# A change to a kernel

A Trainium2 kernel in Tile for eight cores. Each change is traced through the code before it is run; then its result is given, and at the end why.

## The inputs

From the reference program:

~~~python
kernel_name = 'mk_adj_resnorm_d2_adj_r2_16832d'
~~~

The reference program's inputs, by name, type and shape, before any split over the cores:

~~~text
x: bfloat16 [8, 1024, 64]
adj: bfloat16 [1024, 1024]
L0_gnn_H: bfloat16 [1024, 64]
L0_gnn_W: bfloat16 [64, 64]
L0_gnn_W_ind: bfloat16 [64, 64]
L0_gnn_a_node: bfloat16 [64]
L0_gnn_a_gn: bfloat16 [64]
L0_gnn_a_ge: bfloat16 [64]
L0_gnn_fcW: bfloat16 [64, 128]
L0_gnn_fcb: bfloat16 [128]
L0_gnn_av: bfloat16 [128]
L1_gnn_Wh: bfloat16 [8, 64, 128]
L1_gnn_bh: bfloat16 [8, 128]
L1_gnn_W_out: bfloat16 [1024, 64]
L1_gnn_b_out: bfloat16 [64]
~~~

## The kernel

This version passes the check below. Parts that the changes do not touch are left out, as marked.

~~~python
from concourse import mybir
import concourse.bass as bass
F32 = mybir.dt.float32
BF = mybir.dt.bfloat16
U16 = mybir.dt.uint16
I16 = mybir.dt.int16
ALU = mybir.AluOpType
ACT = mybir.ActivationFunctionType
AX = mybir.AxisListType
N = 1024
T = 8
F = 64
E = 64
NHEAD = 8
HID = 128
NPAIR = 6
EPS = 1e-5
BIG = 2.0 ** 100
def input_shard_spec():
    return {"x": (("core_a", "core_b", "hbm"), None, None)}
def kernel(tc, ins, outs):
    nc = tc.nc
# ... lines 23 to 25 left out
    with contextlib.ExitStack() as es:
        cp = es.enter_context(tc.sbuf_pool(name="const", bufs=1))
        l0 = contextlib.ExitStack()
        lp = l0.enter_context(tc.sbuf_pool(name="l0", bufs=1))
        wp = l0.enter_context(tc.sbuf_pool(name="l0work", bufs=2))
        p0 = l0.enter_context(tc.psum_pool(name="p0", bufs=1))
        def big(dt=F32):
            return p0.tile([128, N], dt, name="S", bufs=2)
        def bank(shape=(128, 512), dt=F32):
            return p0.tile(list(shape), dt, name="b", bufs=2)
        def turned():
            return p0.tile([128, N], BF, name="t", bufs=2)
        ok = cp.tile([128, NHEAD + 6, T], F32, name="ok")
        mine = cp.tile([128, T * 64], BF, name="mine")
        every = [cp.tile([128, 8, T * 32], BF, name=f"every{c}") for c in range(2)]
        ld, la = nc.sync.dma_start, nc.scalar.dma_start
        Hn = lp.tile([128, T, E], BF, name="Hn")
        ld(out=Hn[:], in_=ins["L0_gnn_H"][:, :].rearrange("(p t) e -> p t e", t=T))
        xn = lp.tile([128, T, F], BF, name="xn")
        la(out=xn[:], in_=ins["x"][0, :, :].rearrange("(p t) f -> p t f", t=T))
        WW = lp.tile([64, 128], BF, name="WW")
        ld(out=WW[:, 0:64], in_=ins["L0_gnn_W"][:, :])
        r3 = lp.tile([3, 64], BF, name="r3")
# ... lines 49 to 51 left out
        adjT = cp.tile([128, T, N], BF, name="adjT")
# ... lines 53 to 55 left out
        r2 = lp.tile([2, HID], BF, name="r2")
        ld(out=r2[0:1, :], in_=ins["L0_gnn_fcb"][:].rearrange("(o p) -> o p", o=1))
        ld(out=r2[1:2, :], in_=ins["L0_gnn_av"][:].rearrange("(o p) -> o p", o=1))
        fcW = cp.tile([64, HID], BF, name="fcW")
        ld(out=fcW[:], in_=ins["L0_gnn_fcW"][:, :])
        WhP = cp.tile([128, 4, HID], BF, name="WhP")
        for a in range(2):
            ld(out=WhP[64 * a:64 * a + 64, :, :], in_=ins["L1_gnn_Wh"][a::2, :, :].rearrange("j f d -> f j d"))
        bhr = cp.tile([NHEAD, HID], BF, name="bhr")
        ld(out=bhr[:], in_=ins["L1_gnn_bh"][:, :])
        Wo = cp.tile([128, NHEAD, 64], BF, name="Wo")
        ld(out=Wo[:], in_=ins["L1_gnn_W_out"][:, :].rearrange("(h d) c -> d h c", d=128))
        bo = cp.tile([128, 64], BF, name="bo")
        ld(out=bo[:], in_=ins["L1_gnn_b_out"][:].partition_broadcast(128))
        ident = cp.tile([128, 128], BF, name="ident")
# ... lines 71 to 73 left out
        nident = cp.tile([128, 128], BF, name="nident")
        g.tensor_scalar(out=nident[:], in0=ident[:], scalar1=-BIG, scalar2=None, op0=ALU.mult)
        iok = lp.tile([128, 512], I16, name="iok")
        g.iota(iok[:], pattern=[[1, 512]], base=0, channel_multiplier=0)
        stri = lp.tile([128, 128], BF, name="stri")
# ... lines 79 to 81 left out
        p1 = lp.tile([128, 1], F32, name="p1")
        g.iota(p1[:], pattern=[[0, 1]], base=1, channel_multiplier=1, allow_small_or_imprecise_dtypes=True)
        r0 = lp.tile([128, T + 1], F32, name="r0")
        v.memset(r0[:], 0.0)
        zer = lp.tile([128, T * E], BF, name="zer")
        v.memset(zer[:], 0.0)
        ones = cp.tile([128, 128], BF, name="ones")
        v.memset(ones[:], 1.0)
        neg1 = lp.tile([128, 1], F32, name="neg1")
        g.memset(neg1[:], -1.0)
        eps = cp.tile([128, 1], F32, name="eps")
        g.memset(eps[:], EPS)
        warm = cp.tile([128, 1], F32, name="warm")
        def warm_table(func, after):
            s.activation(out=warm[:], in_=after, func=func)
        hn = cp.tile([128, T, 65], BF, name="hn")
        g.memset(hn[:, :, 64:65], 1.0)
        xin = lp.tile([128, T, 65], BF, name="xin")
        xa = cp.tile([128, T, 65], BF, name="xa")
        g.memset(xa[:, :, 64:65], 1.0)
        selD = cp.tile([128, 4, 128], BF, name="selD")
# ... lines 103 to 106 left out
        sel = cp.tile([128, 4], BF, name="sel")
# ... lines 108 to 111 left out
        YT = cp.tile([128, NHEAD, N], BF, name="YT")
# ... lines 113 to 115 left out
        def bankb():
            return bank((128, N), BF)
        def transposes(dst, src_of_t, rows, r0=0):
            for t in range(T):
                pe.transpose(dst[r0:r0 + rows, t * 128:(t + 1) * 128], src_of_t(t), ident[:])
        def halves(ps, c):
            return ps[:].rearrange("p (q c) -> p q c", q=2)[:, :, 0:4 * c].rearrange("p q (t f) -> p q t f", t=4)
        def by_half(ap):
            return ap.rearrange("p (q t) f -> p q t f", q=2)
        m1 = lp.tile([128, T * E], BF, name="m1")
        v.tensor_scalar(out=m1[:], in0=Hn[:].rearrange("p t e -> p (t e)"), scalar1=0.0, scalar2=None, op0=ALU.is_gt)
        negn = lp.tile([128, T, E], BF, name="negn")
        v.tensor_scalar(out=negn[:].rearrange("p t e -> p (t e)"), in0=m1[:], scalar1=1.0, scalar2=BIG, op0=ALU.subtract, op1=ALU.mult)
        cs = lp.tile([128, T, E], F32, name="cs")
        v.tensor_tensor_scan(out=cs[:].rearrange("p t e -> p (t e)"), data0=m1[:], data1=zer[:], initial=0.0, op0=ALU.add, op1=ALU.add)
        v.tensor_copy(out=r0[:, 1:T + 1], in_=cs[:, :, E - 1])
        deg = lp.tile([128, T], BF, name="deg")
        v.tensor_tensor(out=deg[:], in0=r0[:, 1:T + 1], in1=r0[:, 0:T], op=ALU.subtract)
        ps = bank()
        pe.matmul(ps[:, 0:T], lhsT=stri[:], rhs=deg[:], start=True, stop=True)
        hd = lp.tile([128, T], F32, name="hd")
        v.tensor_scalar(out=hd[:], in0=deg[:], scalar1=0.5, scalar2=-0.5, op0=ALU.mult, op1=ALU.add)
        cen = lp.tile([128, T], F32, name="cen")
        v.scalar_tensor_tensor(out=cen[:], in0=ps[:, 0:T], scalar=-1.0, in1=hd[:], op0=ALU.mult, op1=ALU.subtract)
        pad = lp.tile([128, T], F32, name="pad")
        v.tensor_tensor(out=pad[:], in0=ps[:, 0:T], in1=r0[:, 0:T], op=ALU.subtract)
        ps = bankb()
        transposes(ps, lambda t: xn[:, t, :], 64)
        xT = lp.tile([64, N], BF, name="xT")
        s.copy(out=xT[:], in_=ps[0:64, :])
        xTn = lp.tile([64, N], BF, name="xTn")
        s.copy(out=xTn[:].rearrange("f (p t) -> f t p", t=T), in_=ps[0:64, :].rearrange("f (t p) -> f t p", t=T))
        ps = bankb()
        pe.transpose(ps[0:64, 0:64], WW[:, 0:64], ident[0:64, 0:64])
        pe.transpose(ps[0:64, 64:67], r3[:], ident[0:3, 0:3])
        WT = cp.tile([64, 67], BF, name="WT")
        s.copy(out=WT[:], in_=ps[0:64, 0:67])
        ps = bank()
        pe.matmul(ps[0:64, 0:2], lhsT=WT[:, 0:64], rhs=WT[:, 64:66], start=True, stop=True)
        W3 = lp.tile([64, 66], BF, name="W3")
        g.tensor_copy(out=W3[:, 0:64], in_=WW[:, 0:64])
        s.copy(out=W3[:, 64:66], in_=ps[0:64, 0:2])
        ps = big()
# ... lines 159 to 161 left out
        ps = bank()
        for t in range(T):
            pe.matmul(ps[:, t * 64:(t + 1) * 64], lhsT=xTn[:, t * 128:(t + 1) * 128], rhs=WW[:, 64:128], start=(t == 0), stop=True, skip_group_check=True)
        s.copy(out=xin[:, :, 0:64], in_=ps[:].rearrange("p (t f) -> p t f", t=T))
        sl = lp.tile([128, T], F32, name="sl")
        v.tensor_copy(out=sl[:].rearrange("p (q t) -> p q t", q=2), in_=hp[:, :, :, 64])
        v.scalar_tensor_tensor(out=sl[:], in0=sl[:], scalar=0.2, in1=sl[:], op0=ALU.mult, op1=ALU.max)
        lg = lp.tile([128, T, E], F32, name="lg")
        v.tensor_tensor(out=lg[:], in0=negn[:], in1=sl[:].unsqueeze(2).to_broadcast([128, T, E]), op=ALU.add)
        mt = lp.tile([128, E], BF, name="mt")
        v.tensor_reduce(out=mt[:], in_=lg[:].rearrange("p t e -> p e t"), axis=AX.X, op=ALU.max)
        s.copy(out=by_half(hn[:, :, 0:64]), in_=hp[:, :, :, 0:64])
        tn = cp.tile([128, T, 4], BF, name="tn")
        v.tensor_copy(out=by_half(tn[:, :, 2:3]), in_=hp[:, :, :, 65:66])
        v.tensor_tensor(out=by_half(tn[:, :, 3:4]), in0=hp[:, :, :, 65:66], in1=by_half(tn[:, :, 2:3]), op=ALU.subtract)
        ps = bankb()
        pe.transpose(ps[0:64, 0:128], mt[:], ident[:])
        mx = lp.tile([64, 1], F32, name="mx")
        v.tensor_reduce(out=mx[:], in_=ps[0:64, 0:128], axis=AX.X, op=ALU.max)
        dg = lp.tile([64, 64], BF, name="dg")
        v.tensor_scalar(out=dg[:], in0=ident[0:64, 0:64], scalar1=mx[:], scalar2=None, op0=ALU.mult)
        ps = bank()
# ... lines 184 to 186 left out
        al = lp.tile([128, T, E], BF, name="al")
        s.activation(out=al[:], in_=lg[:], func=ACT.Exp)
        ps = bank()
# ... lines 190 to 192 left out
        rZe = lp.tile([128, 1], F32, name="rZe")
        v.reciprocal(out=rZe[:], in_=ps[:, 64:65])
        agg = cp.tile([128, 64], BF, name="agg")
        v.tensor_scalar(out=agg[:], in0=ps[:, 0:64], scalar1=rZe[:], scalar2=None, op0=ALU.mult)
        ps = bankb()
        pe.transpose(ps[0:64, 0:128], agg[:], ident[:])
        agT = cp.tile([64, 128], BF, name="agT")
# ... lines 200 to 202 left out
        fcbav = cp.tile([128, 2], F32, name="fcbav")
        s.copy(out=fcbav[:], in_=ps2[:, 0:2])
        fcb16 = cp.tile([128, 2], BF, name="fcb16")
        s.copy(out=fcb16[:], in_=ps2[:, 0:2])
        avr = lp.tile([128, 128], BF, name="avr")
        g.tensor_copy(out=avr[:], in_=fcbav[:, 1:2].to_broadcast([128, 128]))
        ea = lp.tile([64, 64], F32, name="ea")
        s.activation(out=ea[:], in_=agT[:, 0:64], func=ACT.Exp)
        v.tensor_scalar(out=ea[:], in0=ea[:], scalar1=1.0, scalar2=-1.0, op0=ALU.min, op1=ALU.add)
        heT = lp.tile([64, 2, 64], BF, name="heT")
        v.tensor_tensor(out=heT[:], in0=ea[:].unsqueeze(1).to_broadcast([64, 2, 64]), in1=agT[:].rearrange("p (a e) -> p a e", a=2), op=ALU.max)
        ps = bank()
        pe.matmul(ps[:, 0:128], lhsT=fcW[:], rhs=heT[:].rearrange("p a e -> p (a e)"), start=True, stop=True)
        the = lp.tile([128, 128], BF, name="the")
        s.activation(out=the[:], in_=ps[:, 0:128], func=ACT.Tanh, bias=fcbav[:, 0:1])
        ps = bank()
# ... lines 219 to 221 left out
        te = lp.tile([128, 2, 2], BF, name="te")
        v.tensor_copy(out=te[:, :, 0], in_=ps[:, 64:66])
        v.tensor_tensor(out=te[:, :, 1], in0=ps[:, 64:66], in1=te[:, :, 0], op=ALU.subtract)
        l2 = cp.tile([128, T, E], F32, name="l2")
        v.tensor_tensor(out=l2[:], in0=negn[:], in1=ps[:, 0:64].unsqueeze(1).to_broadcast([128, T, E]), op=ALU.add)
        m2 = cp.tile([128, T], F32, name="m2")
# ... lines 228 to 230 left out
        def blockdiag(name, src, c, scale=1.0, bias=0.0):
            bd = lp.tile([128, 2, c], BF, name=name)
            g.memset(bd[:], 0.0)
            for a in range(2):
                g.tensor_scalar(out=bd[64 * a:64 * a + 64, a, :], in0=src[64 * a:64 * a + 64, :], scalar1=scale, scalar2=bias,
                                op0=ALU.mult, op1=ALU.add)
            return bd
# ... lines 238 to 240 left out
        NQ = 4 * T
        v.tensor_scalar(out=ok[:, NHEAD + 1, :], in0=deg[:], scalar1=1.0, scalar2=None, op0=ALU.is_ge)
        room = lp.tile([128, T], F32, name="room")
        v.tensor_tensor(out=room[:], in0=hd[:], in1=cen[:], op=ALU.subtract)
        v.tensor_scalar(out=ok[:, NHEAD + 2, :], in0=room[:], scalar1=511.0, scalar2=None, op0=ALU.is_le)
        SEL = lp.tile([128, T, 512], BF, name="SEL")
        for t in range(T):
            ab = wp.tile([128, 512], BF, name="ab")
            s.activation(out=ab[:], in_=iok[:], func=ACT.Abs, bias=cen[:, t:t + 1])
            v.tensor_scalar(out=SEL[:, t, :], in0=ab[:], scalar1=hd[:, t:t + 1], scalar2=None, op0=ALU.is_le)
        SNT = lp.tile([128, NQ, 128], BF, name="SNT")
# ... lines 252 to 254 left out
        ipv = halves(ip, 65)
# ... lines 256 to 261 left out
        pm = lp.tile([128, 4, T, E], BF, name="pm")
        for j in range(4):
            v.tensor_scalar(out=pm[:, j, :, :], in0=cs[:], scalar1=-128.0 * j, scalar2=None, op0=ALU.add)
        SET = lp.tile([128, NQ, E], BF, name="SET")
# ... lines 266 to 271 left out
        SEE = lp.tile([128, NQ // 2, 128], BF, name="SEE")
# ... lines 273 to 278 left out
        def gather_n(dst, q, rhs, start, stop):
            pe.matmul(dst, lhsT=SEL[:, q // 4, (q % 4) * 128:(q % 4 + 1) * 128], rhs=rhs, start=start, stop=stop, skip_group_check=True)
        def gather_e(dst, q, table, start, stop):
            pe.matmul(dst, lhsT=SEE[:, q // 2, :], rhs=table[:], start=start, stop=stop, skip_group_check=True)
        mask = cp.tile([128, T, N], BF, name="mask")
        ps = bank()
        pe.matmul(ps[:, 0:1], lhsT=fcW[:], rhs=ones[0:64, 0:1], start=True, stop=True)
        fcb2 = cp.tile([128, 2], F32, name="fcb2")
        g.tensor_copy(out=fcb2[:, 0:1], in_=fcbav[:, 0:1])
        v.tensor_tensor(out=fcb2[:, 1:2], in0=fcbav[:, 0:1], in1=ps[:, 0:1], op=ALU.subtract)
        rdg = lp.tile([128, 2, 2, 4], F32, name="rdg")
        pr = cp.tile([128, 2, T, 64], BF, name="pr")
        prT = lp.tile([64, 2, N], BF, name="prT")
        c2 = cp.tile([128, 2, T], F32, name="c2")
        def pair_score(k, src, slot_t, slot_f, slot_s):
            v.reciprocal(out=rdg[:, k, :, :], in_=rdg[:, k, :, :])
            pt_ = slot_t()
            pf = slot_f()
            sc = slot_s()
            th = wp.tile([128, N], BF, name="th")
            for c in range(2):
                v.tensor_tensor(out=pr[:, k, 4 * c:4 * c + 4, :], in0=src[:, c, :, 0:64], in1=rdg[:, k, c, :].unsqueeze(2).to_broadcast([128, 4, 64]), op=ALU.mult)
                for t in range(4 * c, 4 * c + 4):
                    pe.transpose(pt_[0:64, t * 128:(t + 1) * 128], pr[:, k, t, :], ident[:])
                cs_ = slice(c * 512, (c + 1) * 512)
                (v.tensor_copy if k else s.copy)(out=prT[:, k, cs_], in_=pt_[0:64, cs_])
                pe.matmul(pf[:, cs_], lhsT=fcW[:], rhs=prT[:, k, cs_], start=True, stop=True)
                s.activation(out=th[:, cs_], in_=pf[:, cs_], func=ACT.Tanh, bias=fcb2[:, k:k + 1])
            for t in range(T):
                pe.matmul(sc[:, t:t + 1], lhsT=th[:, t * 128:(t + 1) * 128], rhs=fcb16[:, 1:2], start=(t == 0), stop=(t == T - 1), skip_group_check=True)
            return sc
        v.tensor_scalar(out=rdg[:, 0, :, :], in0=ipv[:, :, :, 64], scalar1=1.0, scalar2=None, op0=ALU.max)
        sc = pair_score(0, ipv, lambda: big()[:].bitcast(BF), big, lambda: big()[:, 0:T])
        v.tensor_copy(out=c2[:, 0, :], in_=sc[:, 0:T])
        xi = cp.tile([128, T, 64], F32, name="xi")
        g.tensor_tensor(out=xi[:], in0=xn[:], in1=pr[:, 0, :, :], op=ALU.add)
        wps = bank((128, NQ, 4))
        for q in range(0, NQ, 2):
            for k in range(2):
                gather_n(wps[:, q + k, :], q + k, tn[:, q // 4, :], q + k == 0, False)
            gather_e(wps[:, q:q + 2, :], q, bte, False, q == NQ - 2)
        wl = lp.tile([128, NQ, 4], F32, name="wl")
        v.tensor_copy(out=wl[:], in_=wps[:])
        wb = lp.tile([128, NQ, 2], F32, name="wb")
        wlv = wl[:].rearrange("p q (a b) -> p q a b", a=2)
        v.tensor_tensor(out=wb[:], in0=wlv[:, :, :, 0], in1=wlv[:, :, :, 1], op=ALU.add)
        be = lp.tile([128, NQ], F32, name="be")
        s.activation(out=be[:], in_=wb[:, :, 1], func=ACT.Tanh, scale=0.5)
        w = lp.tile([128, NQ], F32, name="w")
        s.activation(out=w[:], in_=wb[:, :, 0], func=ACT.Exp)
        v.tensor_scalar(out=be[:], in0=be[:], scalar1=0.5, scalar2=0.5, op0=ALU.mult, op1=ALU.add)
        WU = lp.tile([128, NQ, 65], BF, name="WU")
        g.tensor_copy(out=WU[:, :, 64], in_=w[:])
        gp = big()
        gpv = halves(gp, 65)
        CH = 8
        for q0 in range(0, NQ, CH):
            d = bank((128, CH, 64))
            z = turned()[:].bitcast(F32).rearrange("p (k f) -> p k f", k=CH)
            for k in range(0, CH, 2):
                for kk in range(2):
                    gather_n(d[:, k + kk, :], q0 + k + kk, hn[:, (q0 + k) // 4, 0:64], k + kk == 0, False)
                gather_e(d[:, k:k + 2, :], q0 + k, baggm, False, k == CH - 2)
            for k in range(0, CH, 2):
                gather_e(z[:, k:k + 2, :], q0 + k, bagp, k == 0, False)
            tt = wp.tile([128, CH, 64], BF, name="tt")
            v.tensor_tensor(out=tt[:], in0=d[:], in1=be[:, q0:q0 + CH].unsqueeze(2).to_broadcast([128, CH, 64]), op=ALU.mult)
            pe.matmul(z.rearrange("p a f -> p (a f)"), lhsT=ident[:], rhs=tt[:].rearrange("p a f -> p (a f)"), start=False, stop=True, skip_group_check=True)
            ez = wp.tile([128, CH, 64], BF, name="ez")
            s.activation(out=ez[:], in_=z, func=ACT.Exp, bias=neg1[:])
            u = wp.tile([128, CH, 64], BF, name="u")
            v.scalar_tensor_tensor(out=u[:], in0=ez[:], scalar=1.0, in1=z, op0=ALU.min, op1=ALU.max)
            g.tensor_tensor(out=WU[:, q0:q0 + CH, 0:64], in0=u[:], in1=w[:, q0:q0 + CH].unsqueeze(2).to_broadcast([128, CH, 64]), op=ALU.mult)
            for q in range(q0, q0 + CH):
                t = q // 4
                pe.matmul(gpv[:, t // 4, t % 4, :], lhsT=SNT[:, q, :], rhs=WU[:, q, :], start=(q % 16 == 0), stop=(q % 4 == 3), skip_group_check=True)
        acol = cp.tile([128, 2, T], F32, name="acol")
        junk2 = cp.tile([128, N], BF, name="junk2")
        def column(name, src, value):
            col = cp.tile([128, 1], F32, name=name)
            v.tensor_scalar(out=col[:], in0=src, scalar1=0.0, scalar2=value, op0=ALU.mult, op1=ALU.add)
            return col
        def count_ones(i, one):
            v.tensor_scalar(out=junk2[:], in0=adjT[:, i, :], scalar1=one[:], scalar2=None, op0=ALU.is_equal, op1=ALU.add, accum_out=acol[:, 0, i:i + 1])
        one = column("one0", wb[:, 0, 0:1], 1.0)
        for i in range(4):
            count_ones(i, one)
        ps = bankb()
        for j in range(4):
            pe.transpose(ps[:, j * 128:(j + 1) * 128], WhP[:, j, :], ident[:])
        pe.transpose(ps[:, 512:512 + NHEAD], bhr[:], ident[0:NHEAD, 0:NHEAD])
        WhT = cp.tile([128, NHEAD, 64], BF, name="WhT")
        s.copy(out=WhT[:].rearrange("p h f -> p (h f)"), in_=ps[:, 0:512])
        bhT = cp.tile([128, NHEAD], F32, name="bhT")
        v.tensor_copy(out=bhT[:], in_=ps[:, 512:512 + NHEAD])
        bhb = cp.tile([128, NHEAD, 128], BF, name="bhb")
        s.copy(out=bhb[:], in_=bhT[:].unsqueeze(2).to_broadcast([128, NHEAD, 128]))
        ps = bank()
        for h in range(NHEAD):
            pe.matmul(ps[0:64, h * 64:(h + 1) * 64], lhsT=WhT[:, h, :], rhs=WhT[:, h, :], start=True, stop=True)
        G = cp.tile([64, NHEAD, 64], BF, name="G")
        s.copy(out=G[:], in_=ps[0:64, :].rearrange("p (h f) -> p h f", h=NHEAD))
        ps = bank()
        for j in range(4):
            pe.matmul(ps[:, j * 128:(j + 1) * 128], lhsT=WhT[:, 2 * j:2 * j + 2, :].rearrange("p a f -> p (a f)"),
                      rhs=Wo[:, 2 * j:2 * j + 2, :].rearrange("p a f -> p (a f)"), start=True, stop=True)
        WWP = cp.tile([128, 4, 64], BF, name="WWP")
# ... lines 386 to 388 left out
        ps = bank()
        for h in range(NHEAD):
            pe.matmul(ps[:, 0:64], lhsT=bhb[:, h, :], rhs=Wo[:, h, :], start=(h == 0), stop=(h == NHEAD - 1))
        bWo = cp.tile([128, 64], F32, name="bWo")
        s.activation(out=bWo[:], in_=ps[:, 0:64], func=ACT.Copy, scale=0.01)
        v.tensor_copy(out=rdg[:, 1, :, :], in_=gpv[:, :, :, 64])
        sc = pair_score(1, gpv, bankb, big, lambda: bank())
        dif = lp.tile([128, T, 64], F32, name="dif")
        v.scalar_tensor_tensor(out=dif[:], in0=pr[:, 1, :, :], scalar=-1.0, in1=pr[:, 0, :, :], op0=ALU.add, op1=ALU.subtract)
        cg = lp.tile([128, T], F32, name="cg")
        v.tensor_tensor(out=cg[:], in0=sc[:, 0:T], in1=c2[:, 0, :], op=ALU.subtract)
        s.activation(out=cg[:], in_=cg[:], func=ACT.Tanh, scale=0.5)
        v.tensor_scalar(out=cg[:], in0=cg[:], scalar1=0.5, scalar2=0.5, op0=ALU.mult, op1=ALU.add)
        warm_table(ACT.Sqrt, cg[:, 0:1])
        v.tensor_tensor(out=dif[:], in0=dif[:], in1=cg[:].unsqueeze(2).to_broadcast([128, T, 64]), op=ALU.mult)
        v.tensor_tensor(out=dif[:], in0=dif[:], in1=xi[:], op=ALU.add)
        def layernorm(src, wp):
            st = wp.tile([128, T, 6], F32, name="lnst")
            mv = wp.tile([128, T, 2], F32, name="lnmv")
            for t in range(T):
                v.bn_stats(out=st[:, t, :], in_=src[:, t, :])
            for t in range(T):
                v.bn_aggr(out=mv[:, t, :], in_=st[:, t, :])
            rs = wp.tile([128, T], F32, name="lnrs")
            s.activation(out=rs[:], in_=mv[:, :, 1], func=ACT.Sqrt, bias=eps[:])
            v.reciprocal(out=rs[:], in_=rs[:])
            return mv, rs
        def normed(eng, dst, src, mv, rs, dup=1):
            for t in range(T):
                eng.tensor_scalar(out=dst(t), in0=src[:, t:t + 1, :].to_broadcast([128, dup, 64]), scalar1=mv[:, t, 0:1], scalar2=rs[:, t:t + 1],
                                  op0=ALU.subtract, op1=ALU.mult)
        xd = cp.tile([128, T, 2, 64], BF, name="xd")
        mv, rs = layernorm(dif, lp)
        g.tensor_scalar(out=ok[:, NHEAD + 3, :], in0=mv[:, :, 1], scalar1=0.0, scalar2=None, op0=ALU.is_gt)
        nb = lp.tile([128, T], F32, name="nb")
# ... lines 424 to 438 left out
        def big(dt=F32):
            return psS.tile([128, N], dt, name="S")
        def acc():
            return psA.tile([128, N], F32, name="A")
        pb = tail.enter_context(tc.sbuf_pool(name="ptile", bufs=1, reuse_waits="tile"))
        rZ = cp.tile([128, NHEAD + 1, T], F32, name="rZ")
        pe_order = tail.enter_context(tc.manual_schedule(engines={mybir.EngineType.PE, mybir.EngineType.Pool}))
        warm_table(ACT.Exp, xd[:, T - 1, 0, 0:1])
        XD = pb.tile([128, N], BF, name="XD")
        XE = [pb.tile([128, N], BF, name=f"xe{k}") for k in range(2)]
        XO = [pb.tile([128, N], BF, name=f"xo{k}") for k in range(2)]
        HC = [slice(0, 512), slice(512, 1024)]
        def natural(ap):
            return ap.rearrange("f (p t) -> f t p", t=T)
        def ours(ap):
            return ap.rearrange("f (t p) -> f t p", t=T)
        y0 = big()
        D0 = acc()
        pd0 = pb.tile([128, N], BF, name="pd0")
        XDn = XD[:].rearrange("f (p t) -> f t p", t=T)
        for c in range(2):
            ps = big(BF)
            for t in range(4 * c, 4 * c + 4):
                pe.transpose(ps[:, t * 128:(t + 1) * 128], xd[:, t, :, :].rearrange("p a f -> p (a f)"), ident[:])
            v.tensor_copy(out=XDn[:, 4 * c:4 * c + 4, :], in_=ps[:, HC[c]].rearrange("f (t p) -> f t p", t=4))
            s.copy(out=XE[0][0:64, HC[c]], in_=ps[0:64, HC[c]])
            v.tensor_copy(out=XO[0][64:128, HC[c]], in_=ps[64:128, HC[c]])
        g.tensor_copy(out=XE[1][0:64, :], in_=XE[0][0:64, :])
        g.tensor_copy(out=XO[1][64:128, :], in_=XO[0][64:128, :])
        for c in range(2):
            pe.matmul(y0[:, HC[c]], lhsT=G[:, 0:2, :].rearrange("p a f -> p (a f)"), rhs=XD[0:64, HC[c]], start=True, stop=True)
            v.tensor_tensor(out=pd0[:, HC[c]], in0=y0[:, HC[c]], in1=XD[:, HC[c]], op=ALU.mult)
        for c in (1, 0):
            s.copy(out=YT[0:64, 0, HC[c]], in_=y0[0:64, HC[c]])
        for c in range(2):
            pe.matmul(D0[:, HC[c]], lhsT=selD[:, 0, :], rhs=pd0[:, HC[c]], start=True, stop=True)
            s.copy(out=ours(XE[0][64:128, :])[:, :, 64 * c:64 * c + 64], in_=D0[64:128, HC[c]].rearrange("f (p t) -> f t p", t=T))
        def products(j, by_act=False):
            ps = big()
            for c in range(2):
                pe.matmul(ps[:, c * 512:(c + 1) * 512], lhsT=G[:, 2 * j:2 * j + 2, :].rearrange("p a f -> p (a f)"),
                          rhs=XD[0:64, c * 512:(c + 1) * 512], start=True, stop=True)
            pd = pb.tile([128, N], BF, name=f"pd{j}")
            ys = wp.tile([128, N], BF, name="ys")
            (s.copy if by_act else v.tensor_copy)(out=ys[:], in_=ps[:])
            v.tensor_tensor(out=pd[:], in0=ys[:], in1=XD[:], op=ALU.mult)
            g.tensor_copy(out=YT[0:64, 2 * j, :], in_=ys[0:64, :])
            g.tensor_copy(out=YT[64:128, 2 * j + 1, :], in_=ys[64:128, :])
            return pd
        pds = [pd0]
        def shift_rows(pairs, Dp):
            for c in range(2):
                for j in pairs:
                    pe.matmul(Dp[:, HC[c]], lhsT=selD[:, j, :], rhs=pds[j][:, HC[c]], start=(j == pairs[0]), stop=(j == pairs[-1]))
            v.tensor_copy(out=ours(XE[1][64:128, :]), in_=natural(Dp[64:128, :]))
            v.tensor_copy(out=ours(XO[1][0:64, :]), in_=natural(Dp[0:64, :]))
        def first_odd():
            s.copy(out=YT[64:128, 1, :], in_=y0[64:128, :])
            v.tensor_copy(out=ours(XO[0][0:64, :]), in_=natural(D0[0:64, :]))
        STEPS = NHEAD * T
        LAG = 4
        pts = {}
        zcol = column("zcol", xd[:, 0, 0, 0:1], 0.0)
        def make_mask(i):
            v.tensor_scalar(out=mask[:, i, :], in0=adjT[:, i, :], scalar1=zcol[:], scalar2=None, op0=ALU.is_equal, op1=ALU.add, accum_out=acol[:, 1, i:i + 1])
# ... lines 504 to 506 left out
        def view(av):
            return av[:].rearrange("p (q c) -> p q c", q=2)[:, :, 0:260].rearrange("p q (t f) -> p q t f", t=4)
        def av_mm(avv, pt, vals, i):
            for t in range(T):
                pe.matmul(avv[:, t // 4, t % 4, :], lhsT=pt[:, t * 128:(t + 1) * 128], rhs=vals[:, i, :],
                          start=(i == 0 and t % 4 == 0), stop=(i == T - 1), skip_group_check=True)
        def s_mm(lhs, rhs, K, i, stop=True):
            sp = big()
            for c in range(2):
                cs = slice(c * 512, (c + 1) * 512)
                pe.matmul(sp[:, cs], lhsT=lhs[0:K, i * 128:(i + 1) * 128], rhs=rhs[0:K, cs], start=True, stop=stop)
            return sp
        def head_S(k):
            h, i = divmod(k, T)
            sp = s_mm(YT[:, h, :], (XO if h % 2 else XE)[0 if h < 2 else 1], 128, i)
            ex = pb.tile([128, N], BF, name="ex", bufs=4)
            s.activation(out=ex[:], in_=sp[:], func=ACT.Exp)
            pt = pb.tile([128, N], BF, name="pt", bufs=LAG + 4)
            (g if i in (2, 6) and h < NHEAD - 1 or i == 2 else v).tensor_tensor(out=pt[:], in0=ex[:], in1=adjT[:, i, :], op=ALU.mult)
            pts[k] = pt
        def normalised(avv, col, dst):
            v.reciprocal(out=rZ[:, col, :].rearrange("p (q t) -> p q t", q=2), in_=avv[:, :, :, 64])
            v.tensor_tensor(out=dst, in0=avv[:, :, :, 0:64],
                            in1=rZ[:, col, :].rearrange("p (q t) -> p q t", q=2).unsqueeze(3).to_broadcast([128, 2, 4, 64]), op=ALU.mult)
        avas, cats = {}, {}
        def turn(j, split=False):
            an = ans[j]
            avas[j] = pb.tile([128, N], BF, name=f"ava{j}")
            if not split:
                nc.sync.dma_start_transpose(out=avas[j][:].rearrange("p (t n) -> p t n", t=T), in_=an[:].rearrange("p q t a f -> p (q t a f)"))
                return
            ps = big(BF)
            transposes(ps, lambda t: an[:, t // 4, t % 4, :, :].rearrange("p a f -> p (a f)"), 128)
            s.copy(out=avas[j][:, 0:512], in_=ps[:, 0:512])
            v.tensor_copy(out=avas[j][:, 512:1024], in_=ps[:, 512:1024])
        def project(h, by_act=False):
            j, a = h // 2, h % 2
            u = big()
            for c in range(2):
                cs = slice(c * 512, (c + 1) * 512)
                pe.matmul(u[:, cs], lhsT=WhP[64 * a:64 * a + 64, j, :], rhs=avas[j][64 * a:64 * a + 64, cs], start=True, stop=True)
            cats[h] = pb.tile([128, N], BF, name=f"cat{h}")
            if by_act:
                s.activation(out=cats[h][:], in_=u[:], func=ACT.Relu, bias=bhT[:, h:h + 1])
            else:
                v.tensor_scalar(out=cats[h][:], in0=u[:], scalar1=bhT[:, h:h + 1], scalar2=0.0, op0=ALU.add, op1=ALU.max)
        def prefetch_out():
            g.memset(h2v[:, :, 64:65], 1.0)
            g.memset(Y2[64:128, :], 1.0)
        h2v = pb.tile([128, T, 65], BF, name="h2v")
        Y2 = pb.tile([128, N], BF, name="Y2")
        due = {}
        for m in range(STEPS):
            due.setdefault(m + LAG + {0: 2, 1: 1, 2: 1}.get(m % T, 0), []).append(m)
        extra = {1: [first_odd], 4: [lambda: pds.append(products(1))], 7: [lambda: pds.append(products(2))], 10: [lambda: pds.append(products(3, True))], 13: [lambda: shift_rows((1, 2, 3), big())]}
        for i in range(T):
            extra.setdefault(T * min(i + 2, T - 1) + (5 if i < 6 else 2), []).append(lambda i=i: make_mask(i))
        extra.setdefault(T + 6, []).append(prefetch_out)
        for j in range(3):
            k0 = (2 * j + 2) * T + LAG
            extra.setdefault(k0, []).append(lambda j=j: turn(j))
            extra.setdefault(k0 + T - 2, []).append(lambda j=j: project(2 * j))
            extra.setdefault(k0 + T + 3, []).append(lambda j=j: project(2 * j + 1))
        for k in range(STEPS + LAG + 3):
            if k < STEPS:
                head_S(k)
            for f in extra.get(k, []):
                f()
            for m in due.get(k, []):
# ... lines 576 to 579 left out
                if i == T - 1:
                    if h % 2 == 0:
                        ans[h // 2] = wp.tile([128, 2, 4, 2, 64], BF, name="an")
# ... lines 583 to 585 left out
        def houts(lhs, rhs, last=False):
            for t in range(T):
                pe.matmul(hout[:, t, :], lhsT=lhs[:, t * 128:(t + 1) * 128], rhs=rhs, start=first[0], stop=last, skip_group_check=True)
                first[0] = False
# ... lines 590 to 600 left out
        h2a = pb.tile([128, T, 67], BF, name="h2a")
        v.scalar_tensor_tensor(out=h2a[:, :, 0:64], in0=hout, scalar=0.99, in1=bWo[:].unsqueeze(1).to_broadcast([128, T, 64]),
                               op0=ALU.mult, op1=ALU.add)
        for i in range(T):
            nc.sync.dma_start(out=h2v[:, i, 0:64], in_=h2a[16 * i:16 * i + 16, :, 0:64])
        junk = acc()
        def keep_warm(n):
            for _ in range(n):
                pe.matmul(junk[:, 0:512], lhsT=ident[:], rhs=XE[0][:, 0:512], start=True, stop=True, skip_group_check=True)
        keep_warm(4)
        X2 = pb.tile([66, N], BF, name="X2")
        hT = [big(BF), big(BF)]
        for c in range(2):
            for t in range(4 * c, 4 * c + 4):
                pe.transpose(hT[c][0:64, t * 128:(t + 1) * 128], h2a[:, t, 0:64], ident[:])
        keep_warm(8)
        sq = wp.tile([128, T, 64], F32, name="lnsq")
        s.activation(out=sq[:], in_=h2a[:, :, 0:64], func=ACT.Square)
        D2 = pb.tile([128, T], F32, name="D2")
        v.tensor_reduce(out=D2[:], in_=sq[:], axis=AX.X, op=ALU.add, negate=True)
        v.tensor_copy(out=h2a[:, :, 64], in_=D2[:])
        g.tensor_scalar(out=ok[:, NHEAD + 4, :], in0=D2[:], scalar1=0.0, scalar2=None, op0=ALU.is_lt)
        v.tensor_tensor(out=h2a[:, :, 65], in0=D2[:], in1=h2a[:, :, 64], op=ALU.subtract)
        ps = big(BF)
        transposes(ps, lambda t: h2a[:, t, 64:66], 2, 64)
        v.tensor_copy(out=X2[64:66, :], in_=ps[64:66, :])
        Y2v = Y2[0:64, :].rearrange("f (p t) -> f t p", t=T)
# ... lines 628 to 634 left out
        def out_S(i):
            by_pe = i % 2 == 1
            sp = s_mm(Y2, X2, 66, i, not by_pe)
            pt = pb.tile([128, N], BF, name="pt", bufs=LAG + 4)
# ... lines 639 to 643 left out
            else:
                lm = wp.tile([128, N], F32, name="lm")
# ... lines 646 to 657 left out
        res = pb.tile([128, T, 64], F32, name="res")
        pos = pb.tile([128, T, 64], F32, name="pos")
# ... lines 660 to 662 left out
        st = pb.tile([128, T, 6], F32, name="st")
        mv = pb.tile([128, T, 2], F32, name="mv")
        rs = pb.tile([128, T], F32, name="rs")
        nb = pb.tile([128, T], F32, name="nb")
        HT = [slice(0, 4), slice(4, 8)]
# ... lines 668 to 688 left out
        seen = pb.tile([128, T], F32, name="seen")
        g.tensor_tensor(out=seen[:], in0=acol[:, 0, :], in1=acol[:, 1, :], op=ALU.add)
        g.tensor_scalar(out=ok[:, NHEAD + 5, :], in0=seen[:], scalar1=float(N), scalar2=None, op0=ALU.is_ge)
        in_range = pb.tile([128, NHEAD + 1, T], F32, name="in_range")
# ... lines 693 to 695 left out
        okb = pb.tile([128, (NHEAD + 6) * T], BF, name="okb")
# ... lines 697 to 699 left out
        total = pb.tile([1, 2], F32, name="total")
        s.activation(out=pos[0:1, :, :].rearrange("p t f -> p (t f)")[:, 0:(NHEAD + 6) * T], in_=cnt[0:1, 0:(NHEAD + 6) * T], func=ACT.Copy, accum_out=total[:, 0:1])
        slow = cp.tile([1, 1], mybir.dt.int32, name="slow")
        g.tensor_scalar(out=slow[:], in0=total[:, 0:1], scalar1=128.0 * (NHEAD + 6) * T, scalar2=None, op0=ALU.is_lt)
        def general():
            with tc.sbuf_pool(name="gen", bufs=1) as fb, tc.sbuf_pool(name="genwork", bufs=2) as fw, tc.psum_pool(name="genp", bufs=2) as fp:
                def wide(dt=F32):
                    return fp.tile([128, N], dt, name="wide")
                def small(dt=F32):
                    return fp.tile([128, 512], dt, name="small")
                adjn = fb.tile([128, T, N], BF, name="adjn")
                nc.sync.dma_start(out=adjn[:], in_=ins["adj"][:, :].rearrange("(p t) m -> p t m", t=T))
                bhB = fb.tile([128, NHEAD * HID], BF, name="bhB")
                nc.sync.dma_start(out=bhB[:], in_=ins["L1_gnn_bh"][:, :].rearrange("h d -> (h d)").partition_broadcast(128))
                aggB = fb.tile([128, E, 64], BF, name="aggB")
# ... lines 715 to 722 left out
                aeB = fb.tile([128, 64], F32, name="aeB")
                v.tensor_copy(out=aeB[:], in_=ps[:, 0:64])
                hg = fb.tile([128, T], F32, name="hg")
                v.tensor_tensor(out=hg[:], in0=tn[:, :, 2], in1=tn[:, :, 3], op=ALU.add)
                v.tensor_scalar(out=hg[:], in0=hg[:], scalar1=0.5, scalar2=None, op0=ALU.mult)
                z = fb.tile([128, E, 64], F32, name="z")
                ez = fb.tile([128, E, 64], F32, name="ez")
                gs = fb.tile([128, T, 64], F32, name="gs")
                for t in range(T):
                    be = fw.tile([128, E], F32, name="be")
                    s.activation(out=be[:], in_=aeB[:], func=ACT.Tanh, scale=0.5, bias=hg[:, t:t + 1])
                    v.tensor_scalar(out=be[:], in0=be[:], scalar1=0.5, scalar2=0.5, op0=ALU.mult, op1=ALU.add)
                    cf = fw.tile([128, E], F32, name="cf")
                    zc = fw.tile([128, 1], F32, name="zc")
# ... lines 737 to 750 left out
                gT = fb.tile([64, N], BF, name="gT")
                v.tensor_copy(out=gT[:], in_=ps[0:64, :])
                ps = wide()
                th = fb.tile([128, N], BF, name="th")
# ... lines 755 to 760 left out
                cg = fb.tile([128, T], F32, name="cg")
# ... lines 762 to 767 left out
                y = fb.tile([128, T, 2, 64], BF, name="y")
                mv, rs = layernorm(gs, fb)
                normed(v, lambda t: y[:, t, :, :], gs, mv, rs, dup=2)
                def both_orders(name, src_of_t, rows):
                    ps = wide(BF)
                    transposes(ps, src_of_t, rows)
                    q_ = fb.tile([rows, N], BF, name=name + "q")
                    n_ = fb.tile([rows, N], BF, name=name + "n")
                    v.tensor_copy(out=q_[:], in_=ps[0:rows, :])
                    v.tensor_copy(out=n_[:].rearrange("f (p t) -> f t p", t=T), in_=ps[0:rows, :].rearrange("f (t p) -> f t p", t=T))
                    return q_, n_
                def gat(hq, hk, vals, t, width):
# ... lines 780 to 782 left out
                    sm = fw.tile([128, N], F32, name="sm")
                    v.tensor_tensor(out=sm[:], in0=ps[:], in1=adjn[:, t, :], op=ALU.mult)
                    eq = fw.tile([128, N], F32, name="eq")
                    v.tensor_scalar(out=eq[:], in0=sm[:], scalar1=0.0, scalar2=-1e16, op0=ALU.is_equal, op1=ALU.mult)
                    v.tensor_tensor(out=sm[:], in0=sm[:], in1=eq[:], op=ALU.add)
                    nm = fw.tile([128, 2], F32, name="nm")
                    v.tensor_reduce(out=nm[:, 0:1], in_=sm[:], axis=AX.X, op=ALU.max, negate=True)
                    p_ = fw.tile([128, N], BF, name="p_")
# ... lines 791 to 795 left out
                    pts_ = fw.tile([128, N], BF, name="pts_")
# ... lines 797 to 800 left out
                    r = fw.tile([128, width], F32, name=f"r{width}")
# ... lines 802 to 804 left out
                h2 = fb.tile([128, T, 64], F32, name="h2")
                for h in range(NHEAD):
# ... lines 807 to 809 left out
                    for nm_, src in (("hq", yq), ("hk", yn)):
# ... lines 811 to 813 left out
                        hh = fw.tile([128, N], BF, name=nm_)
# ... lines 815 to 819 left out
                    hv = fw.tile([128, T, HID], BF, name="hv")
                    v.tensor_copy(out=hv[:].rearrange("p t d -> p (t d)"), in_=ps[:])
                    for t in range(T):
                        r = gat(hs[0], hs[1], lambda i: hv[:, i, :], t, HID)
                        v.tensor_tensor(out=r[:], in0=r[:], in1=bhB[:, h * HID:(h + 1) * HID], op=ALU.add)
                        ct = fw.tile([128, HID], BF, name="ct")
# ... lines 826 to 828 left out
                        cT = fw.tile([128, 128], BF, name="cT")
# ... lines 830 to 836 left out
                h2b = fb.tile([128, T, 64], BF, name="h2b")
# ... lines 838 to 842 left out
                ov = fb.tile([128, T, 64], BF, name="ov")
# ... lines 844 to 863 left out
~~~

## The check

Each version is built for the chip and then run in the instruction-level simulator with its race detector on. The run must end, and the outputs must be finite and agree with the reference within bounds. A version can fail by a data race, a semaphore race, a deadlock, NaN or inf, wrong values, a read of memory that it has not written, or a refusal by the build. The simulator fills memory that was never written with NaN and refuses most reads of bytes that still belong to an earlier tile. Tile gives a tile its slot at its first write; tiles of one tag take their slots in the order in which the code first writes them, while other ready work may be reordered; a deadlock over slots is found when the kernel is built.

## Change 1, to the kernel above

~~~diff
--- before.py
+++ after.py
@@ -300,28 +300,21 @@
                 v.tensor_tensor(out=pr[:, k, 4 * c:4 * c + 4, :], in0=src[:, c, :, 0:64], in1=rdg[:, k, c, :].unsqueeze(2).to_broadcast([128, 4, 64]), op=ALU.mult)
                 for t in range(4 * c, 4 * c + 4):
                     pe.transpose(pt_[0:64, t * 128:(t + 1) * 128], pr[:, k, t, :], ident[:])
+            for c in range(2):
                 cs_ = slice(c * 512, (c + 1) * 512)
-                (v.tensor_copy if k else s.copy)(out=prT[:, k, cs_], in_=pt_[0:64, cs_])
+                (v.tensor_copy if k and c == 0 else s.copy)(out=prT[:, k, cs_], in_=pt_[0:64, cs_])
                 pe.matmul(pf[:, cs_], lhsT=fcW[:], rhs=prT[:, k, cs_], start=True, stop=True)
                 s.activation(out=th[:, cs_], in_=pf[:, cs_], func=ACT.Tanh, bias=fcb2[:, k:k + 1])
             for t in range(T):
                 pe.matmul(sc[:, t:t + 1], lhsT=th[:, t * 128:(t + 1) * 128], rhs=fcb16[:, 1:2], start=(t == 0), stop=(t == T - 1), skip_group_check=True)
             return sc
-        v.tensor_scalar(out=rdg[:, 0, :, :], in0=ipv[:, :, :, 64], scalar1=1.0, scalar2=None, op0=ALU.max)
-        sc = pair_score(0, ipv, lambda: big()[:].bitcast(BF), big, lambda: big()[:, 0:T])
-        v.tensor_copy(out=c2[:, 0, :], in_=sc[:, 0:T])
-        xi = cp.tile([128, T, 64], F32, name="xi")
-        g.tensor_tensor(out=xi[:], in0=xn[:], in1=pr[:, 0, :, :], op=ALU.add)
         wps = bank((128, NQ, 4))
         for q in range(0, NQ, 2):
             for k in range(2):
                 gather_n(wps[:, q + k, :], q + k, tn[:, q // 4, :], q + k == 0, False)
             gather_e(wps[:, q:q + 2, :], q, bte, False, q == NQ - 2)
-        wl = lp.tile([128, NQ, 4], F32, name="wl")
-        v.tensor_copy(out=wl[:], in_=wps[:])
         wb = lp.tile([128, NQ, 2], F32, name="wb")
-        wlv = wl[:].rearrange("p q (a b) -> p q a b", a=2)
-        v.tensor_tensor(out=wb[:], in0=wlv[:, :, :, 0], in1=wlv[:, :, :, 1], op=ALU.add)
+        v.tensor_reduce(out=wb[:], in_=wps[:].rearrange("p q (a b) -> p q a b", a=2), axis=AX.X, op=ALU.add)
         be = lp.tile([128, NQ], F32, name="be")
         s.activation(out=be[:], in_=wb[:, :, 1], func=ACT.Tanh, scale=0.5)
         w = lp.tile([128, NQ], F32, name="w")
@@ -329,6 +322,13 @@
         v.tensor_scalar(out=be[:], in0=be[:], scalar1=0.5, scalar2=0.5, op0=ALU.mult, op1=ALU.add)
         WU = lp.tile([128, NQ, 65], BF, name="WU")
         g.tensor_copy(out=WU[:, :, 64], in_=w[:])
+        v.tensor_scalar(out=rdg[:, 0, :, :], in0=ipv[:, :, :, 64], scalar1=1.0, scalar2=None, op0=ALU.max)
+        sc = pair_score(0, ipv, lambda: big()[:].bitcast(BF), big, lambda: big()[:, 0:T])
+        v.tensor_copy(out=c2[:, 0, :], in_=sc[:, 0:T])
+        xi = cp.tile([128, T, 64], F32, name="xi")
+        g.tensor_tensor(out=xi[:], in0=xn[:], in1=pr[:, 0, :, :], op=ALU.add)
+        pr1 = lp.tile([128, T, 64], F32, name="pr1")
+        g.tensor_scalar(out=pr1[:], in0=pr[:, 0, :, :], scalar1=1.0, scalar2=None, op0=ALU.add)
         gp = big()
         gpv = halves(gp, 65)
         CH = 8
@@ -348,7 +348,7 @@
             s.activation(out=ez[:], in_=z, func=ACT.Exp, bias=neg1[:])
             u = wp.tile([128, CH, 64], BF, name="u")
             v.scalar_tensor_tensor(out=u[:], in0=ez[:], scalar=1.0, in1=z, op0=ALU.min, op1=ALU.max)
-            g.tensor_tensor(out=WU[:, q0:q0 + CH, 0:64], in0=u[:], in1=w[:, q0:q0 + CH].unsqueeze(2).to_broadcast([128, CH, 64]), op=ALU.mult)
+            (v if q0 + CH == NQ else g).tensor_tensor(out=WU[:, q0:q0 + CH, 0:64], in0=u[:], in1=w[:, q0:q0 + CH].unsqueeze(2).to_broadcast([128, CH, 64]), op=ALU.mult)
             for q in range(q0, q0 + CH):
                 t = q // 4
                 pe.matmul(gpv[:, t // 4, t % 4, :], lhsT=SNT[:, q, :], rhs=WU[:, q, :], start=(q % 16 == 0), stop=(q % 4 == 3), skip_group_check=True)
@@ -394,14 +394,16 @@
         v.tensor_copy(out=rdg[:, 1, :, :], in_=gpv[:, :, :, 64])
         sc = pair_score(1, gpv, bankb, big, lambda: bank())
         dif = lp.tile([128, T, 64], F32, name="dif")
-        v.scalar_tensor_tensor(out=dif[:], in0=pr[:, 1, :, :], scalar=-1.0, in1=pr[:, 0, :, :], op0=ALU.add, op1=ALU.subtract)
+        g.tensor_tensor(out=dif[:], in0=pr[:, 1, :, :], in1=pr1[:], op=ALU.subtract)
         cg = lp.tile([128, T], F32, name="cg")
         v.tensor_tensor(out=cg[:], in0=sc[:, 0:T], in1=c2[:, 0, :], op=ALU.subtract)
         s.activation(out=cg[:], in_=cg[:], func=ACT.Tanh, scale=0.5)
         v.tensor_scalar(out=cg[:], in0=cg[:], scalar1=0.5, scalar2=0.5, op0=ALU.mult, op1=ALU.add)
         warm_table(ACT.Sqrt, cg[:, 0:1])
-        v.tensor_tensor(out=dif[:], in0=dif[:], in1=cg[:].unsqueeze(2).to_broadcast([128, T, 64]), op=ALU.mult)
-        v.tensor_tensor(out=dif[:], in0=dif[:], in1=xi[:], op=ALU.add)
+        for c, en in ((0, v), (1, g)):
+            h = slice(4 * c, 4 * c + 4)
+            en.tensor_tensor(out=dif[:, h, :], in0=dif[:, h, :], in1=cg[:, h].unsqueeze(2).to_broadcast([128, 4, 64]), op=ALU.mult)
+            en.tensor_tensor(out=dif[:, h, :], in0=dif[:, h, :], in1=xi[:, h, :], op=ALU.add)
         def layernorm(src, wp):
             st = wp.tile([128, T, 6], F32, name="lnst")
             mv = wp.tile([128, T, 2], F32, name="lnmv")
@@ -455,24 +457,22 @@
         y0 = big()
         D0 = acc()
         pd0 = pb.tile([128, N], BF, name="pd0")
-        XDn = XD[:].rearrange("f (p t) -> f t p", t=T)
+        XS = pb.tile([128, N], BF, name="XS")
         for c in range(2):
             ps = big(BF)
             for t in range(4 * c, 4 * c + 4):
                 pe.transpose(ps[:, t * 128:(t + 1) * 128], xd[:, t, :, :].rearrange("p a f -> p (a f)"), ident[:])
-            v.tensor_copy(out=XDn[:, 4 * c:4 * c + 4, :], in_=ps[:, HC[c]].rearrange("f (t p) -> f t p", t=4))
-            s.copy(out=XE[0][0:64, HC[c]], in_=ps[0:64, HC[c]])
-            v.tensor_copy(out=XO[0][64:128, HC[c]], in_=ps[64:128, HC[c]])
-        g.tensor_copy(out=XE[1][0:64, :], in_=XE[0][0:64, :])
-        g.tensor_copy(out=XO[1][64:128, :], in_=XO[0][64:128, :])
-        for c in range(2):
-            pe.matmul(y0[:, HC[c]], lhsT=G[:, 0:2, :].rearrange("p a f -> p (a f)"), rhs=XD[0:64, HC[c]], start=True, stop=True)
-            v.tensor_tensor(out=pd0[:, HC[c]], in0=y0[:, HC[c]], in1=XD[:, HC[c]], op=ALU.mult)
-        for c in (1, 0):
-            s.copy(out=YT[0:64, 0, HC[c]], in_=y0[0:64, HC[c]])
+            v.tensor_copy(out=XS[:, HC[c]], in_=ps[:, HC[c]])
+            g.tensor_copy(out=XE[0][0:64, HC[c]], in_=XS[0:64, HC[c]])
+            pe.matmul(y0[:, HC[c]], lhsT=G[:, 0:2, :].rearrange("p a f -> p (a f)"), rhs=XS[0:64, HC[c]], start=True, stop=True)
+            v.tensor_tensor(out=pd0[:, HC[c]], in0=y0[:, HC[c]], in1=XS[:, HC[c]], op=ALU.mult)
+            s.copy(out=YT[0:64, 0, :].rearrange("f (p t) -> f t p", t=T)[:, 4 * c:4 * c + 4, :], in_=y0[0:64, HC[c]].rearrange("f (t p) -> f t p", t=4))
         for c in range(2):
             pe.matmul(D0[:, HC[c]], lhsT=selD[:, 0, :], rhs=pd0[:, HC[c]], start=True, stop=True)
-            s.copy(out=ours(XE[0][64:128, :])[:, :, 64 * c:64 * c + 64], in_=D0[64:128, HC[c]].rearrange("f (p t) -> f t p", t=T))
+            s.copy(out=XE[0][64:128, HC[c]], in_=D0[64:128, HC[c]])
+        g.tensor_copy(out=XO[0][64:128, :], in_=XS[64:128, :])
+        g.tensor_copy(out=XE[1][0:64, :], in_=XS[0:64, :])
+        g.tensor_copy(out=XO[1][64:128, :], in_=XS[64:128, :])
         def products(j, by_act=False):
             ps = big()
             for c in range(2):
@@ -493,13 +493,15 @@
             v.tensor_copy(out=ours(XE[1][64:128, :]), in_=natural(Dp[64:128, :]))
             v.tensor_copy(out=ours(XO[1][0:64, :]), in_=natural(Dp[0:64, :]))
         def first_odd():
-            s.copy(out=YT[64:128, 1, :], in_=y0[64:128, :])
-            v.tensor_copy(out=ours(XO[0][0:64, :]), in_=natural(D0[0:64, :]))
+            s.copy(out=natural(YT[64:128, 1, :]), in_=ours(y0[64:128, :]))
+            v.tensor_copy(out=XO[0][0:64, :], in_=D0[0:64, :])
+        def natural_x():
+            v.tensor_copy(out=natural(XD[:]), in_=ours(XS[:]))
         STEPS = NHEAD * T
         LAG = 4
         pts = {}
-        zcol = column("zcol", xd[:, 0, 0, 0:1], 0.0)
         def make_mask(i):
+            zcol = column(f"zcol{i}", rZ[:, min(i + 2, T - 1) - 1, 0:1], 0.0)
             v.tensor_scalar(out=mask[:, i, :], in0=adjT[:, i, :], scalar1=zcol[:], scalar2=None, op0=ALU.is_equal, op1=ALU.add, accum_out=acol[:, 1, i:i + 1])
         avs = {}
         ans = {}
@@ -558,9 +560,9 @@
         due = {}
         for m in range(STEPS):
             due.setdefault(m + LAG + {0: 2, 1: 1, 2: 1}.get(m % T, 0), []).append(m)
-        extra = {1: [first_odd], 4: [lambda: pds.append(products(1))], 7: [lambda: pds.append(products(2))], 10: [lambda: pds.append(products(3, True))], 13: [lambda: shift_rows((1, 2, 3), big())]}
+        extra = {1: [first_odd], 2: [natural_x], 4: [lambda: pds.append(products(1))], 7: [lambda: pds.append(products(2))], 10: [lambda: pds.append(products(3, True))], 13: [lambda: shift_rows((1, 2, 3), big())]}
         for i in range(T):
-            extra.setdefault(T * min(i + 2, T - 1) + (5 if i < 6 else 2), []).append(lambda i=i: make_mask(i))
+            extra.setdefault(T * min(i + 2, T - 1) + (5 if i < 6 else 4 if i == 6 else 6), []).append(lambda i=i: make_mask(i))
         extra.setdefault(T + 6, []).append(prefetch_out)
         for j in range(3):
             k0 = (2 * j + 2) * T + LAG
@@ -606,7 +608,7 @@
         junk = acc()
         def keep_warm(n):
             for _ in range(n):
-                pe.matmul(junk[:, 0:512], lhsT=ident[:], rhs=XE[0][:, 0:512], start=True, stop=True, skip_group_check=True)
+                pe.matmul(junk[:, 0:512], lhsT=ident[:], rhs=XS[:, 0:512], start=True, stop=True, skip_group_check=True)
         keep_warm(4)
         X2 = pb.tile([66, N], BF, name="X2")
         hT = [big(BF), big(BF)]
~~~

### Trace

1. Hunks in order.
 - `pair_score`: all eight transposes now precede the copies. The k=1, c=1 copy moves to ScalarE. PSUM tags S, b.
 - The k=0 `pair_score` call and `xi` move behind `wps`, `be`, `w`, `WU[:, :, 64]`.
 - `wl` and its add become one `tensor_reduce` into `wb`.
 - New `pr1` in `lp` (2048 bytes; `wl`'s 512 go).
 - The last chunk's `WU` product goes from Pool to VectorE.
 - `dif` is built on Pool from `pr1`; its gating is split into v and g halves.
 - Tail: new `XS` (2048 bytes) in our order. `y0`, `pd0`, `D0` change column order. `XD` is filled by `natural_x` at k=2.
 - `zcol` becomes eight columns read from `rZ`; masks 6 and 7 move to k=60 and 62.
 - `keep_warm` streams `XS`.

2. `pair_score(0)` slots. Tag S has `bufs=2`. `ipv` comes from `ip`, whose allocation is left out; take it as an S tile. Then `ip` and `pt_` fill both slots, and `pf` needs one back. Can `pf` wait for ever? The last read of `ip` is the c=1 `v.tensor_tensor`, which needs only `rdg` and `ip`. It is now traced before `pf`'s first matmul, so the slot frees without help from `pf`. `sc` is first written after the tanh of both halves. By then `pt_` has been copied out, which gives `sc` a slot. `gp` is traced after that and takes a slot released by `pf` or `sc`. No cycle.

3. Bank of `pt_`. The bf16 columns 0..1023 are 2048 bytes, one bank. All transposes now land before the copies. A bf16 transpose overwrites and never accumulates, by the Trainium skill's PSUM page, so clearing bits there harms nothing. For k=1, c=0 is read by v and c=1 by s from the same bank. Those are two engines on one bank of one tile, and Tile serializes such a pair. `pf` halves are 512 fp32 each, one bank per half.

4. For k=1: `pt_` and `sc` are tag b, `pf` is S, as `gp` is. `sc` needs a b slot after earlier b tiles (`bWo`'s `ps`, then `pt_`). Each has readers that do not depend on `sc`. Free.

5. `wb`. `wps` is [128,32,4] fp32, viewed q=32, a=2, b=2, and X reduces b. The old add was b=0 plus b=1. Same sums, shape [128,32,2], fp32 output, one PSUM input on VectorE. The reader `column("one0", wb[:, 0, 0:1], ...)` still finds it written. `wl` has no other printed reader.

6. `pr1` is `pr[:,0]+1` in fp32. The old `dif` was (pr1st − 1) − pr0th; the new is pr1st − (pr0th + 1). They are equal up to fp32 rounding. Pool operands `pr`, `pr1`, `dif`, `cg`, `xi` are all in SBUF, which Pool may reach. In the split, c=0 covers t 0..3 and c=1 covers 4..7, with `cg[:, h]` as [128,4] broadcast to [128,4,64]. Multiply and add of a half use one engine on the same bytes. Is a Pool read of a prior Pool write at risk? Each core touches only its own 16 partitions here, and Tile tracks the dependency anyway. `layernorm` reads both halves behind tracked dependencies.

7. `WU` last chunk: q0=24, 24+8=32=NQ, so v. `u` and `w` are SBUF. The output columns 0:64 are disjoint from column 64 written by g; the matmuls read both.

8. Column orders in the tail. `ps` is in (t p) order, so `XS` is "ours". `y0` = G·`XS` is ours; `pd0` = `y0`·`XS` is ours, both halves aligned. `YT[0:64,0]` must stay natural: the out view "f (p t) -> f t p", sliced t = 4c..4c+3, is [64,4,128]; the in view "f (t p) -> f t p" with t=4 is [64,4,128]. Element (t,p) goes to column 8p+t. For c=0, t=1, p=0: input column 128, output column 1. Correct. c=1 fills t=4..7.
 `D0` is ours, so `XE[0][64:128]` takes a straight copy; formerly natural `D0` was permuted into ours. Same bytes.
 `first_odd`: `natural(YT[64:128,1,:])` from `ours(y0)`, both [64,8,128], and `XO[0][0:64]` straight from `D0`. Also right.

9. Who writes `XD` before its first read? `natural_x` writes all 128 rows, all columns, at k=2. `products(1)` first reads it at k=4. `products` still produces natural `ys` and `pd`, and `shift_rows((1,2,3), ...)` uses pds 1..3 with natural-to-ours copies, so `pd0` in our order is never mixed in. Closed.

10. Who writes `XE[0]`, `XO[0]`, `XE[1]`, `XO[1]`? `XE[0][0:64]` comes from Pool per half, rows 64:128 from s. Head 0 reads at k=0, after both in trace order. `XO[0]`: 64:128 from Pool, 0:64 from `first_odd` at k=1, first read at k=8. Index 1 tiles: Pool copies plus `shift_rows` at k=13, first read at k=16.

11. Manual order on PE and Pool. PE: transposes c0, `y0` c0, transposes c1, `y0` c1, `D0` c0, `D0` c1, head 0. The slot count of `psS` is left out; suppose two. `ps` c0 takes one and `y0` the other. `ps` c1 waits for `ps` c0, whose sole reader is v's copy into `XS`, independent of PE work ahead. `sp` of k=0 then takes `ps` c1's slot, and `sp` of k=1 follows after the exp. `y0` is freed by `first_odd`. Pool's queue begins with `XE` copies that need only `XS`. No circular wait appears.

12. `zcol{i}`. Index `min(i+2,7)-1`: 1,2,3,4,5,6,6,6. Is that `rZ` column written before the read is traced? Head h's last step m=8h+7 is due at 8h+11, where `normalised` would write column h; that call lies in left-out lines, though `normalised` prints `rZ[:, col, :]` and `an` is made there. Mask 0: k=21, column 1 due at 19. Mask 3: k=45, column 4 due at 43. Mask 5: k=61, column 6 due at 59. Mask 6: k=60, after 59. Mask 7: k=62. Since `extra` runs before `due` in an iteration, equality would have failed, but every gap is at least one. The value is 1/Z·0+0, zero for finite `rZ`; the output itself multiplies by that reciprocal. Each name is distinct, so no slot reuse.
 All masks finish by k=62 of 0..70, before `out_S`.

13. Space: `lp` grows 1536 bytes, the tail's `pb` 2048, and `cp` by small columns. The total cannot be formed from the printed lines, and the growth is small. `keep_warm` reads `XS[:, 0:512]`, fully written by the c=0 copy; `junk` feeds nothing printed.

14. Weighing: no step reached a fault. The riskiest new access is `rZ[:, min(i + 2, T - 1) - 1, 0:1]`; the `due` table closes it, mask 6 being tightest at 60 against 59. The column permutations also agree. The forecast is a pass, with residual doubt on the unseen call of `normalised` and on space.

Verdict before the run: it passes the check (chance of passing: 87 in 100).

### Result

The version passed the check.

## Why change 1 passed

A near version read memory that it had not written, or went out of bounds:

~~~text
concourse.bass_interp.WorkerFailure: Worker process crashed during simulation: 1 (exit code 1), 2 (exit code 1), 3 (exit code 1), 4 (exit code 1), 5 (exit code 1), 6 (exit code 1), 7 (exit code 1), 8 (exit code 1)
Worker 1 raised RuntimeError: Attempt to read data for sbuf tensor rZ_905 (id: 127) accessed memory that's uninitialized
(The other workers' errors are in this exception's `raised`, and on stderr.)
~~~

From that version to this one:

~~~diff
--- before.py
+++ after.py
@@ -563,5 +563,5 @@
         extra = {1: [first_odd], 2: [natural_x], 4: [lambda: pds.append(products(1))], 7: [lambda: pds.append(products(2))], 10: [lambda: pds.append(products(3, True))], 13: [lambda: shift_rows((1, 2, 3), big())]}
         for i in range(T):
-            extra.setdefault(T * min(i + 2, T - 1) + (5 if i < 6 else 2), []).append(lambda i=i: make_mask(i))
+            extra.setdefault(T * min(i + 2, T - 1) + (5 if i < 6 else 4 if i == 6 else 6), []).append(lambda i=i: make_mask(i))
         extra.setdefault(T + 6, []).append(prefetch_out)
         for j in range(3):
~~~

The likeliest place to break is the new `column(f"zcol{i}", rZ[:, min(i + 2, T - 1) - 1, 0:1], 0.0)`. It reads a column of `rZ` that some head must have written first. Column h follows head h's last step m = 8h + 7, which `due` places at iteration 8h + 11. Within one iteration the `extra` entries run before the `due` ones, so a mask needs a strictly later iteration.

Masks 6 and 7 both read column 6, due at iteration 59. The near version's `else 2` put both at 56 + 2 = 58, one iteration before that write. Its message, `rZ_905 ... uninitialized`, names the tensor; the line that differs moves only these two masks, and both read column 6. The line `(5 if i < 6 else 4 if i == 6 else 6)` moves them to 60 and 62. Masks 0 to 5 read columns 1 to 6 at iterations 21, 29, 37, 45, 53 and 61, two after the writes at 19, 27, 35, 43, 51 and 59.

The kernel before the change also ran masks 6 and 7 at 58, but its single `zcol` read `xd[:, 0, 0, 0:1]`, already written. The deciding rule comes from the code and the message: a read traced before its write has no writer to depend on.

On a chip. No chip run of this version is shown, and a pass in the simulator leaves that open.

The trace in hindsight. The forecast was right. Step 12 decided it: it set each mask's iteration against the `due` entry of its `rZ` column, found mask 6 at 60 after 59, and noted that equality would fail. The near version's failure at 58 agrees with that order; it does not test equality. Step 12 rested on the left-out call of `normalised`, step 11 on a supposed two slots for `psS`, and step 2 on an assumed S tile for `ip`; step 13 left the space total open. The pass settles that the build accepts the slots and space, and that the outputs agree with the reference within bounds.

To carry over. When a scheduled helper starts reading a value that another schedule entry produces, compute both iterations for every index, the clamped last ones included, and check which list runs first within an iteration.
